# Reordering the softmax, product and layer-norm work of a hand-synchronised graph-attention kernel across PE, ScalarE and VectorE, with a deeper software pipeline for the last block

A Trainium2 kernel in raw Bass, reviewed for correctness before it was run.

## The reference

~~~python
import numpy as np
import jax
import jax.numpy as jnp
def _softmax(x, axis=-1):
    return jax.nn.softmax(x, axis=axis)
def _gelu(x):
    return jax.nn.gelu(x, approximate=True)
def _silu(x):
    return jax.nn.silu(x)
def _sigmoid(x):
    return jax.nn.sigmoid(x)
def _layernorm(x, axis=-1, eps=1e-05):
    m = jnp.mean(x, axis=axis, keepdims=True)
    v = jnp.var(x, axis=axis, keepdims=True)
    return (x - m) / jnp.sqrt(v + eps)
def _scatter_add(tgt, idx, src, axis=0):
    return tgt.at[idx].add(src)
def _segment_sum(src, seg, n):
    return jax.ops.segment_sum(src, seg, n)
kernel_name = 'mk_adj_resnorm_d1_adj_r2_12a254'
def setup_inputs(seed: int=0):
    np.random.seed(seed)
    _w = jnp.asarray
    def _rec_inputs():
        import jax
        import jax.numpy as jnp
        _gk = jax.random.key(seed)
        x = 7.22e-05 + 1 * jax.random.normal(jax.random.fold_in(_gk, 1), (4096, 512), jnp.float32)
        _a = jax.random.bernoulli(jax.random.fold_in(_gk, 2), 0.00195312, (4096, 4096))
        _a = jnp.logical_or(_a, jnp.swapaxes(_a, -1, -2))
        _a = jnp.logical_or(_a, jnp.eye(4096, dtype=bool))
        _af = _a.astype(jnp.float32)
        adj = _af
        return (x, adj)
    x, adj = _rec_inputs()
    def _L0_gnn_setup():
        import jax, jax.numpy as jnp
        import numpy as np
        N = 4096
        D = 512
        key = jax.random.key(seed)
        ks = jax.random.split(key, 13)
        w_scale = 1.0 / np.sqrt(D)
        inp = {'query': jax.random.normal(ks[0], (N, D), dtype=jnp.float32), 'key': jax.random.normal(ks[1], (N, D), dtype=jnp.float32), 'value': jax.random.normal(ks[2], (N, D), dtype=jnp.float32), 'adj_matrix': jax.random.randint(ks[3], (N, N), 0, 2).astype(jnp.float32), 'Wq': jax.random.normal(ks[4], (D, D), dtype=jnp.float32) * w_scale, 'bq': jax.random.normal(ks[5], (D,), dtype=jnp.float32) * 0.01, 'Wk': jax.random.normal(ks[6], (D, D), dtype=jnp.float32) * w_scale, 'bk': jax.random.normal(ks[7], (D,), dtype=jnp.float32) * 0.01, 'Wv': jax.random.normal(ks[8], (D, D), dtype=jnp.float32) * w_scale, 'bv': jax.random.normal(ks[9], (D,), dtype=jnp.float32) * 0.01, 'Wm': jax.random.normal(ks[10], (D, D), dtype=jnp.float32) * w_scale, 'bm': jax.random.normal(ks[11], (D,), dtype=jnp.float32) * 0.01}
        return inp
    _L0_gnn_all = _L0_gnn_setup()
    _L0_gnn_in = {k: v for k, v in _L0_gnn_all.items() if k in ('key', 'value', 'Wq', 'bq', 'Wk', 'bk', 'Wv', 'bv', 'Wm', 'bm')}
    del _L0_gnn_all
    return {'x': x, 'adj': adj, 'L0_gnn_key': _L0_gnn_in['key'], 'L0_gnn_value': _L0_gnn_in['value'], 'L0_gnn_Wq': _L0_gnn_in['Wq'], 'L0_gnn_bq': _L0_gnn_in['bq'], 'L0_gnn_Wk': _L0_gnn_in['Wk'], 'L0_gnn_bk': _L0_gnn_in['bk'], 'L0_gnn_Wv': _L0_gnn_in['Wv'], 'L0_gnn_bv': _L0_gnn_in['bv'], 'L0_gnn_Wm': _L0_gnn_in['Wm'], 'L0_gnn_bm': _L0_gnn_in['bm']}
def reference(x, adj, L0_gnn_key, L0_gnn_value, L0_gnn_Wq, L0_gnn_bq, L0_gnn_Wk, L0_gnn_bk, L0_gnn_Wv, L0_gnn_bv, L0_gnn_Wm, L0_gnn_bm):
    import jax
    import jax.numpy as jnp
    def _L0_gnn_ref(query, key, value, adj_matrix, Wq, bq, Wk, bk, Wv, bv, Wm, bm):
        import jax, jax.numpy as jnp
        import numpy as np
        N = 4096
        D = 512
        q = query @ Wq.T + bq
        k = key @ Wk.T + bk
        v = value @ Wv.T + bv
        scale = q.shape[0] ** 0.5
        scores = jnp.einsum('nd,md->nm', q, k) / scale
        adj_scores = scores * adj_matrix
        adj_scores = jnp.where(jnp.abs(adj_scores) < 1e-05, -1000000000.0, adj_scores)
        prob = jax.nn.softmax(adj_scores, axis=-1)
        x = jnp.einsum('nm,md->nd', prob, v)
        return x @ Wm.T + bm
    x = _layernorm(x + _L0_gnn_ref(x, L0_gnn_key, L0_gnn_value, adj, L0_gnn_Wq, L0_gnn_bq, L0_gnn_Wk, L0_gnn_bk, L0_gnn_Wv, L0_gnn_bv, L0_gnn_Wm, L0_gnn_bm), axis=-1)
    return x
_drawn_inputs = setup_inputs
def setup_inputs(seed=0):
    import zlib
    import numpy as np
    out = dict(_drawn_inputs(seed))
    spreads = {}
    factors = {'L0_gnn_bq': 64.0, 'L0_gnn_bk': 64.0, 'L0_gnn_bv': 6.107, 'L0_gnn_bm': 5.687}
    for name, (base, spread) in spreads.items():
        noise = np.random.default_rng([zlib.crc32(name.encode()), seed]).standard_normal(out[name].shape)
        drawn = base * np.exp(spread * noise) if base else spread * noise
        out[name] = jnp.asarray(drawn.astype(out[name].dtype))
    for name, factor in factors.items():
        out[name] = (out[name] * factor).astype(out[name].dtype)
    return out
~~~

## The kernel before

This version passed the check below.

Parts that the change does not touch are left out, as marked.

~~~python
from contextlib import ExitStack
import concourse.bass as bass
from concourse import mybir
ALU = mybir.AluOpType
ACT = mybir.ActivationFunctionType
AX = mybir.AxisListType
F32 = mybir.dt.float32
F32R = mybir.dt.float32r
BF16 = mybir.dt.bfloat16
I32 = mybir.dt.int32
P = 128
N = 4096
D = 512
C = D // P
W = 512
G = W // P
NB = N // W
SCALE = 1.0 / float(N) ** 0.5
CUT = 1e-5
MASKED = -1e9
EPS = 1e-5
LN_OPS = 5 + 3 * 3
def gnn_attention_kernel(nc, x, adjT, xT, key, keyT, valT, Wq, Wk, Wv, WmT, bq, bk, bv, bm, ident_in,
# ... lines 24 to 28 left out
    with ExitStack() as ctx:
        def sb(name, shape, dt=F32, where=ctx):
            return where.enter_context(nc.sbuf_tensor(name, [P] + shape, dt))
        def sem(name):
            return ctx.enter_context(nc.semaphore(name))
        acc = ctx.enter_context(nc.psum_tensor("acc", [P, G, W], F32))
        ps = ctx.enter_context(nc.psum_tensor("ps", [P, G, W], F32))
# ... lines 36 to 51 left out
        k_hl = sb("k_hl", [G, C, 2, P], F32R)
        with ExitStack() as whole:
            x_in_s = sb("x_in_s", [C, 2, W], F32, whole)
        x_hl = sb("x_hl", [C, 2, W], F32R)
# ... lines 56 to 58 left out
        y = sb("y", [G, W])
        with ExitStack() as early:
            m_h, m_l = (sb(n, [C, D], F32R, early) for n in ("m_h", "m_l"))
            wq_s, wk_s, wv_s, wm_s = (sb(n, [C, D], F32, early) for n in ("wq_s", "wk_s", "wv_s", "wm_s"))
# ... lines 63 to 66 left out
            lo1 = sb("lo1", [C, W], F32R, early)
            with ExitStack() as parts:
                wq_h, wq_l, wk_h, wk_l, wm_h, wm_l = (sb(n, [C, D], F32R, parts) for n in
                                                      ("wq_h", "wq_l", "wk_h", "wk_l", "wm_h", "wm_l"))
# ... lines 71 to 74 left out
        v_s = sb("v_s", [NB * G, D])
        with ExitStack() as stream:
            raw0 = sb("raw0", [C, W], F32, stream)
            hi0, lo0 = sb("hi0", [C, W], F32R, stream), sb("lo0", [C, W], F32R, stream)
# ... lines 79 to 112 left out
        mx_spread = sem("mx_spread")
        mx_all_done = sem("mx_all_done")
        sh_done = sem("sh_done")
        exp_done = sem("exp_done")
        sum_done = sem("sum_done")
        rowsum_in = sem("rowsum_in")
        rinv_done = sem("rinv_done")
# ... lines 120 to 124 left out
        ln_op = sem("ln_op")
        sq_done = sem("sq_done")
        ln_done = sem("ln_done")
        norm_done = sem("norm_done")
        def valued(j, g):
            return 4 * NB + 8 * j + g + 1 + (4 if isinstance(j, int) and j == NB - 1 else 0)
        def scored(t, g, block0=False):
            if block0:
                return 4 * NB + 8 * t + g + 1 + (0 if isinstance(t, int) and t == NB - 1 else 4)
            return 12 * NB + 4 * (t - NB) + g + 1
        MX0 = 3
        block = ctx.enter_context(nc.Block())
        @block.sync
        def _(sp):
# ... lines 139 to 160 left out
            def load_x(b):
                for c in range(C):
                    sp.dma_start(x_in_s[:, c, 1], xT[b, :, c]).then_inc(x_in[c], 16)
            with sp.Fori(0, NB // 2 - 1) as pair:
                for k in range(2):
                    load_raw(k, keyT[2 * pair + k + 2], 2 * pair + k + 1)
# ... lines 167 to 178 left out
            for k in range(2):
                sp.wait_ge(k_stored[k], 16 * NB // 2)
            def tile(b, j, t, before, block0=False):
                for g in range(G + 1):
                    if g < G:
                        sp.wait_ge(group, scored(before, g, block0))
                        load_key(j, g)
                    if g:
                        load_adj(b, j, t, g - 1)
            def stream_b(j):
                load_raw(0, valT[j], NB + j)
                sp.wait_ge(c_done, j)
                sp.dma_start(y[:], key_t[j]).then_inc(y_in, 16)
            with sp.Fori(1, NB - 1) as j:
                stream_b(j)
                tile(0, j, j, j - 1, block0=True)
            load_raw(0, valT[NB - 1], 2 * NB - 1)
            sp.wait_ge(c_done, NB - 1)
            sp.dma_start(y[:], key_t[NB - 1]).then_inc(y_in, 16)
            tile(0, NB - 1, NB - 1, NB - 2, block0=True)
            tile(1, 0, NB, NB - 1, block0=True)
            load_x(1)
            sp.wait_ge(c_done, NB)
            sp.dma_start(y[:], x_t[0]).then_inc(y_in, 16)
            tile(1, 1, NB + 1, NB)
            def turn_y(b):
                sp.wait_ge(ln_done, 4 * b + 4)
                sp.dma_start(out_t[b], y[:]).then_inc(out_stored, 16)
                sp.wait_ge(out_stored, 16 * b + 16)
            with sp.Fori(2, NB) as j:
                t = sp.snap(NB + j)
                tile(1, j, t, t - 1)
            with sp.Fori(2, NB) as b:
                t = sp.snap(NB * b)
                tile(b, 0, t, t - 1)
                load_x(b)
# ... lines 215 to 217 left out
                sp.dma_start(y[:], x_t[b - 1]).then_inc(y_in, 16)
                with sp.Fori(4, NB) as j:
                    tj = sp.snap(NB * b + j)
                    tile(b, j, tj, tj - 1)
            turn_y(NB - 2)
# ... lines 223 to 230 left out
        def _(pe):
            def times(out, a, b, start, stop, last=True):
                n = len(a)
                for i, ((ah, al), (bh, bl)) in enumerate(zip(a, b)):
                    pe.matmul(out, ah, bh, start=start and i == 0, stop=False, skip_group_check=True)
                    pe.matmul(out, ah, bl, start=False, stop=False, skip_group_check=True)
                    mm = pe.matmul(out, al, bh, start=False, stop=stop and i == n - 1, skip_group_check=True)
                return mm
            pe.wait_ge(wqk_in[0], 32)
            for c in range(C):
                pe.matmul(acc[:, c], wk_s[:, 0, c * P:(c + 1) * P], wq_s[:, 0], start=True, stop=False,
                          skip_group_check=True)
            for o in range(1, C):
                pe.wait_ge(w_split, 2 * o)
                for c in range(C):
                    cols = slice(c * P, (c + 1) * P)
                    mm = times(acc[:, c], [(wk_h[:, o, cols], wk_l[:, o, cols])], [(wq_h[:, o], wq_l[:, o])],
                               False, o == C - 1)
                    if o == C - 1:
                        mm.then_inc(wmm, 1)
# ... lines 251 to 272 left out
            for o in range(C):
                pe.matmul(acc[:, 1], bv_r[:, o], wm_s[:, o], start=o == 0, stop=False)
            pe.matmul(acc[:, 1], ones[0:1, :], bm_r[0:1, :], start=False, stop=True).then_inc(wmm, 1)
            def project_key(k, n):
                pe.wait_ge(lo_done, n + 1)
                for e in range(C):
                    pe.wait_ge(acc_free, 4 * n + e + 5)
                    cols = slice(e * P, (e + 1) * P)
                    times(acc[:, e], [(m_h[:, c, cols], m_l[:, c, cols]) for c in range(C)],
                          [(hi[k][:, c], lo[k][:, c]) for c in range(C)], True, True).then_inc(group, 1)
            with pe.Fori(0, NB // 2) as pair:
                for k in range(2):
                    project_key(k, 2 * pair + k)
            def project_value(j, groups=range(G)):
                for e in groups:
                    if e == 0:
                        pe.wait_ge(lo_done, NB + j + 1)
                    pe.wait_ge(acc_free, 4 * NB + 4 * j + e + 5)
                    cols = slice(e * P, (e + 1) * P)
                    times(acc[:, e], [(hi[0][:, c, cols], lo[0][:, c, cols]) for c in range(C)],
                          [(wvm_h[:, c], wvm_l[:, c]) for c in range(C)], True, True).then_inc(group, 1)
            def scores(t, g, x_before=None):
                pe.wait_ge(key_in[g], 16 * t + 16)
                pe.wait_ge(s_read, 4 * t + g + 1)
                for c in range(C):
                    if x_before is not None and g == 0:
                        pe.wait_ge(x_lo, x_before + c + 1)
                    mm = times(ps[:, g], [(k_hl[:, g, c, 0], k_hl[:, g, c, 1])],
                               [(x_hl[:, c, 0], x_hl[:, c, 1])], c == 0, c == C - 1)
                mm.then_inc(group, 1)
            def turn_maxima(b):
                pe.wait_ge(mx_done, (4 * NB - 1) * b + 4 * NB - 1)
                for g in range(G):
                    mm = pe.transpose(ps[:, 2, g * P:(g + 1) * P], mx[:, g * P:(g + 1) * P], ident[:])
                mm.then_inc(mx_turned, 1)
            def spread_maxima(b):
                pe.wait_ge(diag_done, b + 1)
                pe.matmul(ps[:, 3], ones[:], diag, start=True, stop=True).then_inc(mx_spread, 1)
            def row_sums(b):
                pe.wait_ge(sum_done, 4 * NB * b + 4 * NB)
                for g in range(G):
                    mm = pe.matmul(ps[:, 2, g:g + 1], psum_p[:, g * P:(g + 1) * P], ones[:, 0:1],
                                   start=True, stop=True)
                mm.then_inc(rowsum_in, 1)
            def product(u, c, first=False, taken=None, last=False):
                pe.wait_ge(pl_done, 4 * u + c + 1)
                pe.wait_ge(vl_done, 4 * u + c + 1)
                for g in range(G):
                    if taken is not None and c == 0:
                        pe.wait_ge(acc_read, taken - G + g + 1)
                    rows = slice(g * P, (g + 1) * P)
                    mm = times(acc[:, g], [(p_h[:, c, rows], p_l[:, c, rows])],
                               [(v_h[:, c % 2], v_l[:, c % 2])], first and c == 0, False)
                    if last:
                        mm.then_inc(result, 1)
                if not last:
                    mm.then_inc(pv_done, 1)
            def step(u):
                for g in range(G):
                    scores(u + NB, g)
                for c in range(4):
                    product(u, c)
            def closing_step(u, b):
                for g in range(G):
                    scores(u + NB, g)
                for c in range(4):
                    product(u, c)
                    if c == 2:
                        turn_maxima(b + 1)
            def opening_step(u, b, x_before):
                scores(u + NB, 0, x_before)
                pe.wait_ge(mx_row_done, b + 1)
                row_sums(b - 1)
                spread_maxima(b)
                scores(u + NB, 1)
                pe.wait_ge(rinv_done, b)
                scores(u + NB, 2)
                pe.wait_ge(mx_all_done, b + 1)
                scores(u + NB, 3)
                pe.wait_ge(sq_done, 4 * b)
                for c in range(4):
                    product(u, c, first=True)
            with pe.Fori(0, NB - 1) as j:
                project_value(j)
                for g in range(G):
                    if g == 0:
                        pe.wait_ge(x_lo, C)
                    scores(j, g)
            for g in range(G):
                scores(NB - 1, g)
            project_value(NB - 1, range(2))
            turn_maxima(0)
            project_value(NB - 1, range(2, 3))
            spread_maxima(0)
            project_value(NB - 1, range(3, 4))
            for g in range(G):
                if g == 2:
                    pe.wait_ge(mx_all_done, 1)
                scores(NB, g, x_before=C)
            for c in range(4):
                product(0, c, first=True)
            with pe.Fori(0, NB - 2) as b:
                with pe.Fori(1, NB - 1) as j:
                    step(pe.snap(NB * b + j))
                closing_step(pe.snap(NB * b + NB - 1), b)
                opening_step(pe.snap(NB * b + NB), b + 1, 4 * b + 2 * C)
            with pe.Fori(1, NB - 1) as j:
                step(pe.snap(NB * (NB - 2) + j))
            closing_step(NB * (NB - 1) - 1, NB - 2)
            last = NB * (NB - 1)
            spread_maxima(NB - 1)
            pe.wait_ge(mx_row_done, NB)
            row_sums(NB - 2)
            for c in range(4):
                product(last, c, first=True, taken=4 * (NB - 1))
            pe.wait_ge(rinv_done, NB - 1)
            with pe.Fori(1, NB - 1) as j:
                u = pe.snap(last + j)
                for c in range(4):
                    product(u, c)
            for c in range(3):
                product(last + NB - 1, c)
            row_sums(NB - 1)
            product(last + NB - 1, 3, last=True)
        @block.scalar
        def _(act):
            def split_hi(k, number, loads, groups):
                act.wait_ge(raw_in[k], 16 * loads)
                if groups is not None:
                    act.wait_ge(group, groups)
                act.activation(hi[k][:], raw[k][:], ACT.Copy).then_inc(hi_done, 1)
            for o in range(1, C):
                act.wait_ge(wqk_in[o], 32)
                act.activation(wk_h[:, o], wk_s[:, o], ACT.Copy).then_inc(w_part, 1)
                act.activation(wq_h[:, o], wq_s[:, o], ACT.Copy).then_inc(w_part, 1)
            for o in range(C):
                act.wait_ge(wvm_in[o], 32)
                act.activation(wv_h[:, o], wv_s[:, o], ACT.Copy).then_inc(w_part, 1)
                act.activation(wm_h[:, o], wm_s[:, o], ACT.Copy).then_inc(w_part, 1)
# ... lines 412 to 418 left out
            def k_parts(k, n, stores):
                for c in range(C):
                    act.wait_ge(group, 4 * n + c + 1)
                    if c == 0 and stores is not None:
                        act.wait_ge(k_stored[k], 16 * stores)
                    act.activation(k_out[k][:, :, c, 0], acc[:, c].rearrange("p (g k) -> p g k", k=P),
# ... lines 425 to 429 left out
            k_parts(1, 1, None)
            with act.Fori(1, NB // 2) as pair:
                for k in range(2):
                    n = 2 * pair + k
# ... lines 434 to 439 left out
            def magnitude(t, g):
                act.wait_ge(s_read, 4 * t + g + 5)
                act.activation(mag[:, g % 2], adj_s[:, g], ACT.Abs).then_inc(mag_done, 1)
            def v_part(u, j, c):
                if not (isinstance(u, int) and u == 0 and c < 2):
                    act.wait_ge(pv_done, 4 * u + c - 1)
                act.activation(v_h[:, c % 2], v_s[:, 4 * j + c], ACT.Copy).then_inc(vh_done, 1)
            def exp(u, c):
                act.wait_ge(sh_done, 4 * u + c + 1)
                act.activation(prob[:, c], prob[:, c], ACT.Exp).then_inc(exp_done, 1)
            def p_part(u, c):
                act.wait_ge(exp_done, 4 * u + c + 1)
                if not (isinstance(u, int) and u == 0):
                    act.wait_ge(pv_done, 4 * u + c - 3)
                act.activation(p_h[:, c], prob[:, c], ACT.Copy).then_inc(ph_done, 1)
            def squares(b, g, to=acc, ops=None):
                if g == 0 or ops is not None:
                    act.wait_ge(ln_op, LN_OPS * b + 1 if ops is None else ops)
                act.activation(to[:, g], y[:, g], ACT.Square, bias=neg_mean[:, g:g + 1],
                               accum_out=ysq[:, g:g + 1]).then_inc(sq_done, 1)
            def normalised(b, g):
                if g == 0:
                    act.wait_ge(ln_op, LN_OPS * b + LN_OPS)
                act.activation(y[:, g], y[:, g], ACT.Identity, bias=shift[:, g:g + 1],
                               scale=rs[:, g:g + 1]).then_inc(ln_done, 1)
            def step(u, j, finish=None, leave=None):
                v_part(u, j, 0)
                v_part(u, j, 1)
                if finish is not None:
                    for g in range(G):
                        squares(finish, g)
                exp(u, 0)
                exp(u, 1)
                p_part(u, 0)
                magnitude(u + NB, 0)
                p_part(u, 1)
                if leave is not None:
                    normalised(leave, 0)
                magnitude(u + NB, 1)
                exp(u, 2)
                exp(u, 3)
                if leave is not None:
                    normalised(leave, 1)
                magnitude(u + NB, 2)
                p_part(u, 2)
                p_part(u, 3)
                if leave is not None:
                    normalised(leave, 2)
                magnitude(u + NB, 3)
                v_part(u, j, 2)
                if leave is not None:
                    normalised(leave, 3)
                v_part(u, j, 3)
            def last_step(u, j, more=True, before=lambda place: None):
                v_part(u, j, 0)
                exp(u, 3)
                for c in range(4):
                    if c:
                        v_part(u, j, c)
                    p_part(u, c)
                    if c and more:
                        exp(u + 1, c - 1)
                    before(c)
            def squares_between(place):
                squares(NB - 2, place, x_hl[:, :, 0])
            def normalised_between(place):
                for g in ((), (0,), (1,), (2, 3))[place]:
                    normalised(NB - 2, g)
            x_parts(0)
            with act.Fori(0, NB - 1) as j:
                split_hi(0, None, j + NB // 2 + 2, 4 * NB + 4 + 8 * j)
                for g in range(G):
                    magnitude(j, g)
            for g in range(G):
                magnitude(NB - 1, g)
            x_parts(1)
            act.wait_ge(group, 12 * NB)
            step(0, 0)
            with act.Fori(1, NB) as j:
                step(act.snap(j), j)
            def turn_over(b, u):
                x_parts(b + 2)
                step(u, 0, finish=b)
                step(u + 1, 1, leave=b)
            with act.Fori(0, NB - 2) as b:
                u = act.snap(NB * b + NB)
                turn_over(b, u)
                with act.Fori(2, NB) as j:
                    step(act.snap(u + j), j)
            last = NB * (NB - 1)
            for c in range(3):
                exp(last, c)
            last_step(last, 0, before=squares_between)
            last_step(last + 1, 1, before=normalised_between)
            with act.Fori(2, NB - 1) as j:
                last_step(act.snap(last + j), j)
            last_step(last + NB - 1, NB - 1, more=False)
            for g in range(G):
                squares(NB - 1, g, x_hl[:, :, 1], ops=LN_OPS * (NB - 1) + g + 1)
            act.wait_ge(ln_op, LN_OPS * NB + G - 1)
            for g in range(2):
                act.activation(y[:, g], y[:, g], ACT.Identity, bias=shift[:, g:g + 1],
                               scale=rs[:, g:g + 1]).then_inc(ln_done, 1)
        @block.vector
        def _(dve):
            def minus_hi(lo_part, whole, hi_part):
                return dve.tensor_tensor(lo_part, whole, hi_part.bitcast(F32), ALU.subtract)
            def split_lo(k, number):
                dve.wait_ge(hi_done, number + 1)
                minus_hi(lo[k][:], raw[k][:], hi[k][:]).then_inc(lo_done, 1)
            dve.memset(ones[:], 1.0).then_inc(reps, 1)
            for o in range(1, C):
                for i, (w, high, low) in enumerate(((wk_s, wk_h, wk_l), (wq_s, wq_h, wq_l))):
                    dve.wait_ge(w_part, 2 * o - 1 + i)
                    minus_hi(low[:, o], w[:, o], high[:, o]).then_inc(w_split, 1)
            dve.wait_ge(b_in, 80)
            dve.wait_ge(reps, 1)
            for o in range(C):
                dve.tensor_scalar(bq_r[:, o], ones[:], bq_c[:, o:o + 1], None, ALU.mult)
                last = dve.tensor_scalar(bv_r[:, o], ones[:], bv_c[:, o:o + 1], None, ALU.mult)
            last.then_inc(reps, 1)
            for o in range(C):
                for i, (w, high, low) in enumerate(((wv_s, wv_h, wv_l), (wm_s, wm_h, wm_l))):
                    dve.wait_ge(w_part, 2 * (C - 1) + 2 * o + 1 + i)
                    minus_hi(low[:, o], w[:, o], high[:, o]).then_inc(w_split, 1)
# ... lines 565 to 581 left out
            def k_parts(k, n):
                for c in range(C):
                    dve.wait_ge(k_hi, 4 * n + c + 1)
                    dve.scalar_tensor_tensor(k_out[k][:, :, c, 1], acc[:, c].rearrange("p (g k) -> p g k", k=P),
                                             kbias[:, c:c + 1], k_out[k][:, :, c, 0].bitcast(F32), ALU.add,
                                             ALU.subtract).then_inc(acc_free, 1)
            with dve.Fori(0, NB // 2) as pair:
                for k in range(2):
                    split_lo(1 - k, 2 * pair + k + 1)
# ... lines 591 to 599 left out
            def v_tile(j):
                for c in range(G):
                    last = isinstance(j, int) and j == NB - 1
                    dve.wait_ge(group, 12 * NB if last else valued(j, c))
                    dve.tensor_tensor(v_s[:, bass.ds(4 * j + c, 1)], acc[:, c], vbias[:], ALU.add).then_inc(acc_free, 1)
            def weighted(j, t, g, groups):
                dve.wait_ge(group, groups)
                dve.wait_ge(adj_in[g], 16 * t + 16)
                dve.scalar_tensor_tensor(adj_s[:, g], ps[:, g], c_all[:, bass.ds(4 * j + g, 1)],
                                         adj_s[:, g], ALU.add, ALU.mult).then_inc(s_read, 1)
            def masked(j, t, g):
# ... lines 611 to 613 left out
                dve.scalar_tensor_tensor(t_s[:, g, j], cut[:], MASKED, adj_s[:, g],
                                         ALU.mult, ALU.add).then_inc(t_done, 1)
            def maximum(j, t, g, first):
                if first and g == 0:
                    return
                dve.wait_ge(t_done, 4 * t + g + 1)
                dve.tensor_tensor(mx[:], t_s[:, 0, j] if first and g == 1 else mx[:], t_s[:, g, j],
                                  ALU.max).then_inc(mx_done, 1)
            def row_maxima(b):
                dve.wait_ge(mx_turned, b + 1)
                dve.tensor_reduce(mx_row[:], ps[:, 2].rearrange("p (g k) -> p g k", k=P), AX.X,
# ... lines 625 to 629 left out
            def take_maxima(b):
                dve.wait_ge(mx_spread, b + 1)
                dve.tensor_copy(mx_all[:], ps[:, 3]).then_inc(mx_all_done, 1)
            def shifted(u, j, c):
                dve.tensor_tensor(prob[:, c], t_s[:, c, j], mx_all[:], ALU.subtract).then_inc(sh_done, 1)
            def x_parts(b):
                for c in range(C):
                    dve.wait_ge(x_hi, 4 * b + c + 1)
                    minus_hi(x_hl[:, c, 1], x_in_s[:, c, 1], x_hl[:, c, 0]).then_inc(x_lo, 1)
            def v_part(u, j, c):
                dve.wait_ge(vh_done, 4 * u + c + 1)
                minus_hi(v_l[:, c % 2], v_s[:, 4 * j + c], v_h[:, c % 2]).then_inc(vl_done, 1)
            def p_part(u, c):
                dve.wait_ge(ph_done, 4 * u + c + 1)
                minus_hi(p_l[:, c], prob[:, c], p_h[:, c]).then_inc(pl_done, 1)
            def add_up(u, c, first):
                if first and c == 0:
                    dve.tensor_copy(psum_p[:], prob[:, c]).then_inc(sum_done, 1)
                else:
                    dve.wait_ge(sum_done, 4 * u + c)
                    dve.tensor_tensor(psum_p[:], psum_p[:], prob[:, c], ALU.add).then_inc(sum_done, 1)
            def invert_sums(b):
                dve.wait_ge(rowsum_in, b + 1)
                dve.reciprocal(rinv[:], ps[:, 2, 0:G]).then_inc(rinv_done, 1)
            def take_out(b, g, last=False):
                if g == 0:
                    dve.wait_ge(rinv_done, b + 1)
                    dve.wait_ge(y_in, 16 * (NB + b + 1))
                    if not last:
                        dve.wait_ge(pv_done, 4 * NB * b + 4 * NB)
                if last:
                    dve.wait_ge(result, g + 1)
                dve.scalar_tensor_tensor(y[:, g], acc[:, g], rinv[:, g:g + 1], y[:, g], ALU.mult, ALU.add,
                                         accum_out=ysum[:, g:g + 1]).then_inc(acc_read, 1)
            def ln_step(b, n, more=0):
                if n == 1:
                    dve.wait_ge(acc_read, 4 * b + 4)
                    step_n = dve.tensor_scalar(neg_mean[:], ysum[:], -1.0 / D, None, ALU.mult)
                elif n == 2:
                    dve.wait_ge(sq_done, 4 * b + 4)
                    step_n = dve.tensor_scalar(ve[:], ysq[:], 1.0 / D, EPS, ALU.mult, ALU.add)
                else:
                    dve.wait_ge(ln_op, LN_OPS * b + n - 1 + more)
                    if n == 3:
                        step_n = dve.tensor_scalar(nt[:].bitcast(I32), ve[:].bitcast(I32), 1, None,
                                                   ALU.arith_shift_right)
                    elif n == 4:
                        step_n = dve.tensor_scalar(rs[:].bitcast(I32), nt[:].bitcast(I32), -1.0,
                                                   float(0x5f3759df), ALU.mult, ALU.add)
                    elif n == LN_OPS:
                        step_n = dve.tensor_tensor(shift[:], neg_mean[:], rs[:], ALU.mult)
                    elif n % 3 == 2:
                        step_n = dve.scalar_tensor_tensor(nt[:], rs[:], -0.5, rs[:], ALU.mult, ALU.mult)
                    elif n % 3 == 0:
                        step_n = dve.tensor_tensor(nt[:], nt[:], ve[:], ALU.mult)
                    else:
                        step_n = dve.scalar_tensor_tensor(rs[:], nt[:], 1.5, rs[:], ALU.add, ALU.mult)
                step_n.then_inc(ln_op, 1)
            def ln_steps(b, steps):
                if b is not None:
                    for n in steps:
                        ln_step(b, n)
            def step(u, j, b=None, first=False, closing=False):
                t = u + NB
                if b is not None:
                    v_part(u, j, 0)
                    v_part(u, j, 1)
                    invert_sums(b)
                    for g in range(G):
                        take_out(b, g)
                    ln_step(b, 1)
                    take_maxima(b + 1)
                    dve.wait_ge(mx_all_done, b + 2)
                    shifted(u, j, 0)
                    shifted(u, j, 1)
                else:
                    if first:
                        dve.wait_ge(mx_all_done, 1)
                    shifted(u, j, 0)
                    shifted(u, j, 1)
                    v_part(u, j, 0)
                    v_part(u, j, 1)
                weighted(j, t, 0, scored(t, 0))
                p_part(u, 0)
                masked(j, t, 0)
                weighted(j, t, 1, scored(t, 1))
                p_part(u, 1)
                ln_steps(b, (2,))
                maximum(j, t, 0, first)
                masked(j, t, 1)
                shifted(u, j, 2)
                ln_steps(b, (3,))
                weighted(j, t, 2, scored(t, 2))
                shifted(u, j, 3)
                ln_steps(b, (4,))
                maximum(j, t, 1, first)
                masked(j, t, 2)
                ln_steps(b, (5,))
                weighted(j, t, 3, scored(t, 3))
                p_part(u, 2)
                ln_steps(b, (6,))
                maximum(j, t, 2, first)
                masked(j, t, 3)
                ln_steps(b, (7,))
                v_part(u, j, 2)
                p_part(u, 3)
                ln_steps(b, (8,))
                maximum(j, t, 3, first)
                add_up(u, 0, first)
                ln_steps(b, (9,))
                v_part(u, j, 3)
                ln_steps(b, (10,))
                add_up(u, 1, first)
                ln_steps(b, (11,))
                add_up(u, 2, first)
                ln_steps(b, (12,))
                add_up(u, 3, first)
                ln_steps(b, (13, 14))
            def last_step(u, j, first=False, leave=False, finish=(), more=True):
                for c in range(C):
                    v_part(u, j, c)
                    p_part(u, c)
                    add_up(u, c, first)
                    if more and c:
                        dve.wait_ge(sum_done, 4 * u + c)
                        shifted(u + 1, j + 1, c - 1)
                    if finish and c < 2:
                        ln_steps(NB - 2, finish[c])
                if more:
                    dve.wait_ge(sum_done, 4 * u + C)
                    shifted(u + 1, j + 1, C - 1)
            def first_scores(j, first=False, last=False):
                for g in range(G):
                    weighted(j, j, g, scored(j, g, block0=True))
                    if g:
                        maximum(j, j, g - 1, first)
                    masked(j, j, g)
                maximum(j, j, G - 1, first)
            def first_tiles(j, first=False):
                own_terms(j)
                if first:
                    x_parts(0)
                v_tile(j)
                split_lo(0, NB + 1 + j)
                dve.wait_ge(c_done, j + 1)
                first_scores(j, first)
            first_tiles(0, first=True)
            with dve.Fori(1, NB - 1) as j:
                first_tiles(j)
            own_terms(NB - 1)
            dve.wait_ge(c_done, NB)
            first_scores(NB - 1)
            x_parts(1)
            row_maxima(0)
            take_maxima(0)
            v_tile(NB - 1)
            step(0, 0, first=True)
            with dve.Fori(0, NB - 2) as b:
                with dve.Fori(1, NB) as j:
                    step(dve.snap(NB * b + j), j)
                row_maxima(b + 1)
                x_parts(b + 2)
                step(dve.snap(NB * b + NB), 0, b=b, first=True)
            with dve.Fori(1, NB) as j:
                step(dve.snap(NB * (NB - 2) + j), j)
            row_maxima(NB - 1)
            last = NB * (NB - 1)
            take_maxima(NB - 1)
            dve.wait_ge(mx_all_done, NB)
            for c in range(C):
                shifted(last, 0, c)
            invert_sums(NB - 2)
            for g in range(G):
                take_out(NB - 2, g)
            ln_step(NB - 2, 1)
            last_step(last, 0, first=True)
            last_step(last + 1, 1, finish=(range(2, 8), range(8, LN_OPS + 1)))
            with dve.Fori(2, NB - 1) as j:
                last_step(dve.snap(last + j), j)
            last_step(last + NB - 1, NB - 1, more=False)
            invert_sums(NB - 1)
            for g in range(G):
                take_out(NB - 1, g, last=True)
                dve.wait_ge(acc_read, 4 * (NB - 1) + g + 1)
                dve.tensor_scalar(neg_mean[:, g:g + 1], ysum[:, g:g + 1], -1.0 / D, None, ALU.mult).then_inc(ln_op, 1)
            for n in range(2, LN_OPS + 1):
                ln_step(NB - 1, n, more=G - 1)
            dve.wait_ge(ln_op, LN_OPS * NB + G - 1)
            for g in range(2, G):
                dve.tensor_scalar(y[:, g], y[:, g], rs[:, g:g + 1], shift[:, g:g + 1], ALU.mult,
                                  ALU.add).then_inc(norm_done, 1)
def kernel(x, adj, L0_gnn_key, L0_gnn_value, L0_gnn_Wq, L0_gnn_bq, L0_gnn_Wk, L0_gnn_bk,
           L0_gnn_Wv, L0_gnn_bv, L0_gnn_Wm, L0_gnn_bm):
    import numpy as _np
    import concourse.bacc as _bacc
    from concourse.bass_utils import run_bass_kernel_spmd as _run
    def tiles(a):
        a = _np.asarray(a).reshape(NB, W, C, P)
        return _np.ascontiguousarray(a.transpose(0, 3, 2, 1))
    def column(a):
        return _np.ascontiguousarray(_np.asarray(a).reshape(C, P).T)
    arrays = {
        "x": _np.ascontiguousarray(x), "adjT": _np.ascontiguousarray(_np.asarray(adj).T),
        "xT": tiles(x), "key": _np.ascontiguousarray(L0_gnn_key),
        "keyT": tiles(L0_gnn_key), "valT": tiles(L0_gnn_value),
        "Wq": _np.ascontiguousarray(L0_gnn_Wq), "Wk": _np.ascontiguousarray(L0_gnn_Wk),
        "Wv": _np.ascontiguousarray(L0_gnn_Wv), "WmT": _np.ascontiguousarray(_np.asarray(L0_gnn_Wm).T),
        "bq": column(L0_gnn_bq), "bk": column(L0_gnn_bk), "bv": column(L0_gnn_bv),
        "bm": _np.ascontiguousarray(_np.asarray(L0_gnn_bm).reshape(1, D)),
        "ident": _np.eye(P, dtype=_np.float32),
    }
    nc = _bacc.Bacc("TRN2", target_bir_lowering=False, num_devices=1, dynamic_dma_scratch_size=1024)
    args = [nc.dram_tensor(f"in_{n}_dram", a.shape, F32, kind="ExternalInput").ap() for n, a in arrays.items()]
    k_scratch = nc.dram_tensor("k_scratch", (NB, P, G, C, 2, P), F32, kind="Internal").ap()
    out = nc.dram_tensor("out_dram", (N, D), F32, kind="ExternalOutput").ap()
# ... lines 845 to 848 left out
~~~

## The change

The change aims to shorten the critical path between shifting, exponentiating and splitting probabilities and the PE product. In the steady step, all four shifts are issued early, the splits follow sooner, and the squares are spread between other ScalarE work, so that PE waits per accumulator bank instead of for all four. At the end of each block the row maxima are turned around inside the closing step. The last block runs a pipeline in which value splits, probability splits, exponentials and shifts run several chunks ahead of the product.

~~~diff
--- before.py
+++ after.py
@@ -313,14 +313,16 @@
                 for g in range(G):
                     mm = pe.matmul(ps[:, 2, g:g + 1], psum_p[:, g * P:(g + 1) * P], ones[:, 0:1],
                                    start=True, stop=True)
                 mm.then_inc(rowsum_in, 1)
-            def product(u, c, first=False, taken=None, last=False):
+            def product(u, c, first=False, taken=None, squared=None, last=False):
                 pe.wait_ge(pl_done, 4 * u + c + 1)
                 pe.wait_ge(vl_done, 4 * u + c + 1)
                 for g in range(G):
                     if taken is not None and c == 0:
                         pe.wait_ge(acc_read, taken - G + g + 1)
+                    if squared is not None and c == 0:
+                        pe.wait_ge(sq_done, squared - G + g + 1)
                     rows = slice(g * P, (g + 1) * P)
                     mm = times(acc[:, g], [(p_h[:, c, rows], p_l[:, c, rows])],
                                [(v_h[:, c % 2], v_l[:, c % 2])], first and c == 0, False)
                     if last:
@@ -331,15 +333,17 @@
                 for g in range(G):
                     scores(u + NB, g)
                 for c in range(4):
                     product(u, c)
-            def closing_step(u, b):
+            def closing_step(u, b, last=False):
                 for g in range(G):
                     scores(u + NB, g)
                 for c in range(4):
                     product(u, c)
-                    if c == 2:
+                    if c == (1 if last else 2):
                         turn_maxima(b + 1)
+                    if last and c == 2:
+                        spread_maxima(b + 1)
             def opening_step(u, b, x_before):
                 scores(u + NB, 0, x_before)
                 pe.wait_ge(mx_row_done, b + 1)
                 row_sums(b - 1)
@@ -348,11 +352,10 @@
                 pe.wait_ge(rinv_done, b)
                 scores(u + NB, 2)
                 pe.wait_ge(mx_all_done, b + 1)
                 scores(u + NB, 3)
-                pe.wait_ge(sq_done, 4 * b)
                 for c in range(4):
-                    product(u, c, first=True)
+                    product(u, c, first=True, squared=4 * b)
             with pe.Fori(0, NB - 1) as j:
                 project_value(j)
                 for g in range(G):
                     if g == 0:
@@ -377,11 +380,10 @@
                 closing_step(pe.snap(NB * b + NB - 1), b)
                 opening_step(pe.snap(NB * b + NB), b + 1, 4 * b + 2 * C)
             with pe.Fori(1, NB - 1) as j:
                 step(pe.snap(NB * (NB - 2) + j))
-            closing_step(NB * (NB - 1) - 1, NB - 2)
+            closing_step(NB * (NB - 1) - 1, NB - 2, last=True)
             last = NB * (NB - 1)
-            spread_maxima(NB - 1)
             pe.wait_ge(mx_row_done, NB)
             row_sums(NB - 2)
             for c in range(4):
                 product(last, c, first=True, taken=4 * (NB - 1))
@@ -465,41 +467,48 @@
             def step(u, j, finish=None, leave=None):
                 v_part(u, j, 0)
                 v_part(u, j, 1)
                 if finish is not None:
-                    for g in range(G):
-                        squares(finish, g)
+                    squares(finish, 0)
                 exp(u, 0)
                 exp(u, 1)
                 p_part(u, 0)
+                if finish is not None:
+                    squares(finish, 1)
+                exp(u, 2)
+                p_part(u, 1)
                 magnitude(u + NB, 0)
-                p_part(u, 1)
+                exp(u, 3)
+                if finish is not None:
+                    squares(finish, 2)
                 if leave is not None:
                     normalised(leave, 0)
                 magnitude(u + NB, 1)
-                exp(u, 2)
-                exp(u, 3)
+                p_part(u, 2)
+                p_part(u, 3)
+                if finish is not None:
+                    squares(finish, 3)
                 if leave is not None:
                     normalised(leave, 1)
                 magnitude(u + NB, 2)
-                p_part(u, 2)
-                p_part(u, 3)
                 if leave is not None:
                     normalised(leave, 2)
+                v_part(u, j, 2)
                 magnitude(u + NB, 3)
-                v_part(u, j, 2)
+                v_part(u, j, 3)
                 if leave is not None:
                     normalised(leave, 3)
-                v_part(u, j, 3)
-            def last_step(u, j, more=True, before=lambda place: None):
-                v_part(u, j, 0)
-                exp(u, 3)
-                for c in range(4):
-                    if c:
-                        v_part(u, j, c)
-                    p_part(u, c)
-                    if c and more:
-                        exp(u + 1, c - 1)
+            def last_step(u, j, steps=2, before=lambda place: None):
+                for c in range(C):
+                    for ahead, n in enumerate((c + 1, c + 3, c + 5)):
+                        if n // C <= steps:
+                            un, jn, cn = u + n // C, j + n // C, n % C
+                            if ahead == 0:
+                                v_part(un, jn, cn)
+                            elif ahead == 1:
+                                p_part(un, cn)
+                            else:
+                                exp(un, cn)
                     before(c)
             def squares_between(place):
                 squares(NB - 2, place, x_hl[:, :, 0])
             def normalised_between(place):
@@ -526,15 +535,23 @@
                 turn_over(b, u)
                 with act.Fori(2, NB) as j:
                     step(act.snap(u + j), j)
             last = NB * (NB - 1)
-            for c in range(3):
-                exp(last, c)
+            v_part(last, 0, 0)
+            exp(last, 0)
+            exp(last, 1)
+            p_part(last, 0)
+            p_part(last, 1)
+            exp(last, 2)
+            exp(last, 3)
+            p_part(last, 2)
+            exp(last + 1, 0)
             last_step(last, 0, before=squares_between)
             last_step(last + 1, 1, before=normalised_between)
-            with act.Fori(2, NB - 1) as j:
+            with act.Fori(2, NB - 2) as j:
                 last_step(act.snap(last + j), j)
-            last_step(last + NB - 1, NB - 1, more=False)
+            last_step(last + NB - 2, NB - 2, steps=1)
+            last_step(last + NB - 1, NB - 1, steps=0)
             for g in range(G):
                 squares(NB - 1, g, x_hl[:, :, 1], ops=LN_OPS * (NB - 1) + g + 1)
             act.wait_ge(ln_op, LN_OPS * NB + G - 1)
             for g in range(2):
@@ -688,77 +705,77 @@
             def ln_steps(b, steps):
                 if b is not None:
                     for n in steps:
                         ln_step(b, n)
-            def step(u, j, b=None, first=False, closing=False):
+            def step(u, j, b=None, first=False, closing=None):
                 t = u + NB
                 if b is not None:
-                    v_part(u, j, 0)
-                    v_part(u, j, 1)
                     invert_sums(b)
                     for g in range(G):
                         take_out(b, g)
                     ln_step(b, 1)
                     take_maxima(b + 1)
-                    dve.wait_ge(mx_all_done, b + 2)
-                    shifted(u, j, 0)
-                    shifted(u, j, 1)
-                else:
-                    if first:
-                        dve.wait_ge(mx_all_done, 1)
-                    shifted(u, j, 0)
-                    shifted(u, j, 1)
-                    v_part(u, j, 0)
-                    v_part(u, j, 1)
+                if first:
+                    dve.wait_ge(mx_all_done, 1 if b is None else b + 2)
+                shifted(u, j, 0)
+                shifted(u, j, 1)
+                v_part(u, j, 0)
+                v_part(u, j, 1)
+                shifted(u, j, 2)
+                shifted(u, j, 3)
                 weighted(j, t, 0, scored(t, 0))
                 p_part(u, 0)
+                p_part(u, 1)
                 masked(j, t, 0)
                 weighted(j, t, 1, scored(t, 1))
-                p_part(u, 1)
-                ln_steps(b, (2,))
                 maximum(j, t, 0, first)
                 masked(j, t, 1)
-                shifted(u, j, 2)
+                ln_steps(b, (2,))
+                add_up(u, 0, first)
+                weighted(j, t, 2, scored(t, 2))
                 ln_steps(b, (3,))
-                weighted(j, t, 2, scored(t, 2))
-                shifted(u, j, 3)
+                p_part(u, 2)
+                p_part(u, 3)
                 ln_steps(b, (4,))
                 maximum(j, t, 1, first)
                 masked(j, t, 2)
                 ln_steps(b, (5,))
                 weighted(j, t, 3, scored(t, 3))
-                p_part(u, 2)
                 ln_steps(b, (6,))
                 maximum(j, t, 2, first)
+                v_part(u, j, 2)
                 masked(j, t, 3)
                 ln_steps(b, (7,))
-                v_part(u, j, 2)
-                p_part(u, 3)
+                if closing is not None:
+                    maximum(j, t, 3, first)
+                add_up(u, 1, first)
                 ln_steps(b, (8,))
-                maximum(j, t, 3, first)
-                add_up(u, 0, first)
+                v_part(u, j, 3)
                 ln_steps(b, (9,))
-                v_part(u, j, 3)
+                if closing is None:
+                    maximum(j, t, 3, first)
                 ln_steps(b, (10,))
-                add_up(u, 1, first)
+                add_up(u, 2, first)
                 ln_steps(b, (11,))
-                add_up(u, 2, first)
-                ln_steps(b, (12,))
+                if closing is not None:
+                    row_maxima(closing)
                 add_up(u, 3, first)
-                ln_steps(b, (13, 14))
-            def last_step(u, j, first=False, leave=False, finish=(), more=True):
-                for c in range(C):
-                    v_part(u, j, c)
-                    p_part(u, c)
-                    add_up(u, c, first)
-                    if more and c:
-                        dve.wait_ge(sum_done, 4 * u + c)
-                        shifted(u + 1, j + 1, c - 1)
+                ln_steps(b, (12, 13, 14))
+            def last_step(u, j, steps=2, finish=()):
+                for c in range(C):
+                    for ahead, n in enumerate((c + 1, c + 3, c + 6)):
+                        if n // C <= steps:
+                            un, jn, cn = u + n // C, j + n // C, n % C
+                            if ahead == 0:
+                                v_part(un, jn, cn)
+                            elif ahead == 1:
+                                p_part(un, cn)
+                                add_up(un, cn, False)
+                            else:
+                                dve.wait_ge(sum_done, 4 * (un - 1) + cn + 1)
+                                shifted(un, jn, cn)
                     if finish and c < 2:
                         ln_steps(NB - 2, finish[c])
-                if more:
-                    dve.wait_ge(sum_done, 4 * u + C)
-                    shifted(u + 1, j + 1, C - 1)
             def first_scores(j, first=False, last=False):
                 for g in range(G):
                     weighted(j, j, g, scored(j, g, block0=True))
                     if g:
@@ -784,30 +801,41 @@
             take_maxima(0)
             v_tile(NB - 1)
             step(0, 0, first=True)
             with dve.Fori(0, NB - 2) as b:
-                with dve.Fori(1, NB) as j:
+                with dve.Fori(1, NB - 1) as j:
                     step(dve.snap(NB * b + j), j)
-                row_maxima(b + 1)
+                step(dve.snap(NB * b + NB - 1), NB - 1, closing=b + 1)
                 x_parts(b + 2)
                 step(dve.snap(NB * b + NB), 0, b=b, first=True)
-            with dve.Fori(1, NB) as j:
+            with dve.Fori(1, NB - 1) as j:
                 step(dve.snap(NB * (NB - 2) + j), j)
-            row_maxima(NB - 1)
+            step(NB * (NB - 1) - 1, NB - 1, closing=NB - 1)
             last = NB * (NB - 1)
             take_maxima(NB - 1)
             dve.wait_ge(mx_all_done, NB)
-            for c in range(C):
-                shifted(last, 0, c)
+            shifted(last, 0, 0)
+            shifted(last, 0, 1)
+            v_part(last, 0, 0)
+            p_part(last, 0)
             invert_sums(NB - 2)
             for g in range(G):
                 take_out(NB - 2, g)
             ln_step(NB - 2, 1)
-            last_step(last, 0, first=True)
+            add_up(last, 0, True)
+            shifted(last, 0, 2)
+            shifted(last, 0, 3)
+            for c in range(1, 3):
+                p_part(last, c)
+                add_up(last, c, False)
+                dve.wait_ge(sum_done, 4 * last + c)
+                shifted(last + 1, 1, c - 1)
+            last_step(last, 0)
             last_step(last + 1, 1, finish=(range(2, 8), range(8, LN_OPS + 1)))
-            with dve.Fori(2, NB - 1) as j:
+            with dve.Fori(2, NB - 2) as j:
                 last_step(dve.snap(last + j), j)
-            last_step(last + NB - 1, NB - 1, more=False)
+            last_step(last + NB - 2, NB - 2, steps=1)
+            last_step(last + NB - 1, NB - 1, steps=0)
             invert_sums(NB - 1)
             for g in range(G):
                 take_out(NB - 1, g, last=True)
                 dve.wait_ge(acc_read, 4 * (NB - 1) + g + 1)
~~~

## The check

The check is the build for the chip, then a run in the instruction-level simulator with its race detector on. The run must end, and the outputs must be finite and agree with the reference within bounds. The ways it can end:

A. it passes
B. a data race: two accesses to the same memory (SBUF, PSUM or DRAM) that nothing orders, a PSUM bank conflict among them
C. a semaphore race: a wait that different increments can meet, or an increment or clear that is not ordered with a wait and can change what the wait sees
D. deadlock or hang: instructions wait on each other for ever, whether the build finds the cycle, the simulator stops, or the run times out
E. NaN or inf turns up in an output or on the way
F. wrong values: finite, but they differ from the reference by more than the check allows
G. a read of memory that was never written or still holds another tile's data, or an access out of bounds
H. the build refuses the kernel: no space, an operand or instruction that the hardware rules do not allow, or a check of the builder such as low-precision accumulation
I. the chip stops the program with an error

## The review, before the run

**Accumulator banks against squares: safe.** `squares(b, g)` writes `acc[:, g]`, one 2 KiB bank per `g`. PE now waits `sq_done >= squared - G + g + 1`. With PE's index at b+1 that is 4b+g+1, exactly the increment of `squares(b, g)`. `take_out` has finished by then, because `squares(b, 0)` waits on `ln_op`. PE and ScalarE can be active together, but only on different banks.

**Closing step: safe.**
- `maximum(j, t, 3)` now precedes `row_maxima(closing)`, and PE's `turn_maxima` needs only that maximum.
- In the last block, PE runs product 1, turn, product 2, spread, product 3. Product 3 needs `v_part(u, j, 3)`, which VectorE issues before `row_maxima`, so there is no cycle.
- `ps[:, 2]` and `ps[:, 3]` have been read by `weighted` before they are reused.
- `mx_done` still counts 4·NB−1 per block.
- `diag` appears to be an alias whose definition is not shown. It is safe on `mag` or `mx`, but not on `prob[:, 3]`.

**Last-block pipeline: safe.** NB = 8.
- ScalarE's prologue covers v 0, p 0–2 and exp 0–4. `last_step` continues at v c+1, p c+3 and exp c+5.
- VectorE's prologue covers v 0, p/add 0–2 and shift 0–5, and continues at c+1, c+3 and c+6.
- `steps=2, 1, 0` stops every stream exactly at chunk 31.
- `v_part` waits for product n−2 (two slots) and `p_part` for product n−4 (four slots).
- Every semaphore still receives its increments in chunk order.
- ScalarE's v, p and exp calls of iteration i need VectorE iteration i−1 at the latest, so these streams do not deadlock.
- `ln_steps(NB - 2, …)` waits for squares issued one step earlier.

**Steady-step deadlock: none found.** ScalarE's order is v0 v1 e0 e1 p0 e2 p1 m0 e3 m1 p2 p3 m2 v2 m3 v3. It meets VectorE's needs in order. In the opening step, `squares 3` comes before `v_part 2`, which waits on product 0.

**Same-engine RAW: safe.** The `mx` chain is covered because `masked(g)` lies between successive maxima and each maximum waits on `t_done`. `add_up` follows `p_part`, so the exponentials have landed.

**Least trusted: `prob[:, 3]` across two steady steps on VectorE.** `shifted(u, j, c)` overwrites `prob[:, c]`, which `add_up(u-1, c)` reads.
- Slots 0–2 are covered. `add_up(u-1, 3)` executes `dve.wait_ge(sum_done, 4 * u + c)`, which proves that add-ups 0–2 have completed.
- Slot 3 has only later waits to rely on. Formerly `shifted(u, j, 3)` stood after `masked(j, t, 0)` and `masked(j, t, 1)`. Waits there, or in `maximum`, depended on later VectorE work, so `add_up(u-1, 3)` had finished.
- Now the sequence is `add_up(u-1, 3)`, shifted 0, shifted 1, `v_part` 0, `v_part` 1, shifted 2, shifted 3.
- The only waits in between are `vh_done >= 4u+1` and `4u+2`. They lead back through ScalarE's `pv_done >= 4u` to product (u−1, 3), then to `pl_done` and `vl_done`. Both of those were incremented before `add_up(u-1, 2)`.
- No semaphore therefore shows that `add_up(u-1, 3)` is complete when `shifted(u, j, 3)` writes. Only issue order separates the read from the write.
- The first exposed pair is u = 0 to u = 1, and it recurs in most steps. The step after an opening one is saved by ln steps 12–14.

Whether the detector accepts issue order for a write after a read is the open question. The Trainium skill (VectorE: DVE Perf Modes) says consecutive Vector operations are not a data fence, though its measurements are read-after-write. The kernel treats this very hazard as real: the old `last_step` ended with `dve.wait_ge(sum_done, 4 * u + C)` before shifting slot 3, and the new one waits `4 * (un - 1) + cn + 1`. The steady step has no such wait. `dve.wait_ge(sum_done, 4 * u)` before `shifted(u, j, 3)` would close it.

**Numerics and shapes:** unchanged apart from order.

Chances: A 0.30, B 0.58, C 0.02, D 0.04, E 0.01, F 0.02, G 0.01, H 0.01, I 0.01.

Forecast: B

## The result

The version failed with a data race.

~~~text
RaceCondition: Single-core race (core 0)
WRITE(prob) without proper synchronization with prior op READ(prob) which is DVE instruction #359, but this WRITE is only synchronized with DVE instructions through #358.
Prior Instruction I-3639 : DVE TensorTensor wait:S[sum_done]>=3 out=[dt.float32@psum_p_set:[[512, 128], [1, 512]]] in=[dt.float32@psum_p_set:[[512, 128], [1, 512]], dt.float32@prob_set+1536:[[2048, 128], [1, 512]]] op=AluOpType.add  update:S[sum_done]++1
Current Instruction I-3701 : DVE TensorTensor out=[dt.float32@prob_set+1536:[[2048, 128], [1, 512]]] in=[dt.float32@t_s_set:R[DVE_tmp_3706][[16384, 128], [1, 512]], dt.float32@mx_all_set:[[512, 128], [1, 512]]] op=AluOpType.subtract  update:S[sh_done]++1
~~~

## The repair

A later version passed the same check. Against the failing version:

~~~diff
--- before.py
+++ after.py
@@ -715,18 +715,20 @@
                     ln_step(b, 1)
                     take_maxima(b + 1)
                 if first:
                     dve.wait_ge(mx_all_done, 1 if b is None else b + 2)
                 shifted(u, j, 0)
                 shifted(u, j, 1)
                 v_part(u, j, 0)
                 v_part(u, j, 1)
                 shifted(u, j, 2)
+                if not (isinstance(u, int) and u == 0):
+                    dve.wait_ge(sum_done, 4 * u)
                 shifted(u, j, 3)
                 weighted(j, t, 0, scored(t, 0))
                 p_part(u, 0)
                 p_part(u, 1)
                 masked(j, t, 0)
                 weighted(j, t, 1, scored(t, 1))
                 maximum(j, t, 0, first)
                 masked(j, t, 1)
                 ln_steps(b, (2,))
~~~

## Why

**The lines.** In the steady `step`, the change moved `shifted(u, j, 3)` up, directly behind the first two `v_part` calls and `shifted(u, j, 2)`. It writes `prob[:, 3]`. The last reader of that slot is the previous step's `add_up(u, 3, first)`, which on VectorE stands at or near the end of `step`. From u = 0 to u = 1, no wait between the two proves that this read has finished.

**The message, counted out.** The prior instruction adds `prob_set+1536`. A row of `prob` has 2048 elements and a slot has 512, so this is slot 3. Its wait `S[sum_done]>=3` is `4 * u + c` with c = 3, so u = 0 and the instruction is `add_up(0, 3)`.

The next VectorE write of slot 3 in code order is in the body of `dve.Fori(1, NB - 1)`. On the first trip b = 0 and j = 1, so u = 1. The current instruction is therefore `shifted(1, 1, 3)`, and its register-indexed `t_s` operand fits.

In `step(0, 0, first=True)`, `add_up(0, 2)` stands immediately before `add_up(0, 3)`. If the DVE numbers follow issue order, #358 is `add_up(0, 2)` and #359 is `add_up(0, 3)`. The wait on #359, `sum_done >= 3`, proves that the add-ups of slots 0 to 2 have finished. It proves nothing about #359 itself, which matches "only synchronized with DVE instructions through #358".

**Why the waits in between do not help.** Between the two stand `shifted` 0 and 1, `v_part` 0 and 1, and `shifted` 2.
- The only waits there are `vh_done >= 4u+1` and `4u+2`.
- ScalarE's `v_part` waits for `pv_done` at `4u-1` and `4u`, which reaches back to PE's `product(u-1, 3)`.
- That product waits for `pl_done >= 4u` and `vl_done >= 4u`. VectorE raises both before `add_up(u-1, 2)`.

So the chain returns to VectorE at a point earlier than the read.

**Why the old order passed.** `shifted(u, j, 3)` stood after `p_part(u, 0)`. That call waits `ph_done >= 4u+1`, and ScalarE raises it only after `exp(u, 0)`, which waits for `sh_done >= 4u+1`. VectorE's `shifted(u, j, 0)` raises that, and it was issued after `add_up(u-1, 3)`. The message's "through #358" suggests that the detector counts VectorE's progress in order, so this chain covered the read. Where `first` is false, `maximum(j, t, 0, first)` also stood before the shift, and its `t_done` wait needs `masked(j, t, 0)`, issued after `add_up(u-1, 3)`. The change put both `p_part` calls and that `maximum` behind the fourth shift and so removed an ordering that no line had stated.

**The repair.** The line that cures it is `dve.wait_ge(sum_done, 4 * u)` before `shifted(u, j, 3)`. Each step raises `sum_done` four times, so the value 4u is reached exactly when `add_up(u-1, 3)` completes. The write is then ordered behind the completion of the read. This is a real ordering and does not merely quiet the checker.

The guard `if not (isinstance(u, int) and u == 0)` only leaves out a wait for zero in the first step and plays no part in the cure. In an opening step the new wait is redundant: `invert_sums(b)` waits on `rowsum_in`, and PE's `row_sums(b)` had already waited for the same count.

**Not settled.** The run stopped at its first error. By the code, most later steps lack the same ordering. A step directly after an opening one is covered, because `ln_step` 13 waits for `ln_step` 12, which is issued after `add_up(u, 3, first)`. No run shows the others failing.

## On a chip

Probably only the checker objects, though no chip run is shown. The Trainium skill's page "VectorE: DVE Perf Modes" says that the drain after each operation is no data fence, but the stale data it measured was read-after-write and vanished with one intervening operation. Here the hazard is a write after a read with five VectorE operations between, which that page does not measure.

## The review in hindsight

The review was right in letter and cause. The deciding step was to list every wait between `add_up(u-1, 3)` and the moved `shifted(u, j, 3)`. It followed `vh_done` through ScalarE and PE to `pl_done` and `vl_done`, and saw that both were raised before `add_up(u-1, 2)`. It also named the exposed pair, u = 0 to u = 1, and the wait that the repair later used.

One point could be tighter. To explain why the old order held, it named "Waits there, or in `maximum`". The first part rests on `masked`, whose opening lines are left out. The `t_done` wait in `maximum(j, t, 0, first)` is in full view and supports the review wherever `first` is false. A second chain in full view, which the review did not name, is `p_part(u, 0)`: `ph_done`, `exp_done`, `sh_done`, then `shifted(u, j, 0)`.

## What to carry to other kernels

When instructions of one engine are reordered, list for each moved write the last reader of the same slot, and find a wait that proves that reader has completed, even when both run on that engine. A wait attached to the reader proves only what came before the reader. A round trip through other engines covers the reader only if it returns to an instruction issued at or after it, so a move can drop an ordering that no line stated. A wait on the reader's own completion semaphore, at the exact count, makes the ordering explicit.
